# A change to a kernel

A Trainium2 kernel in raw Bass. Each change is traced through the code before it is run; then its result is given, and at the end why.

## The inputs

From the reference program:

~~~python
kernel_name = 'mk_gnn_preln_d4_gnn_r32_9e9c52'
~~~

The reference program's inputs, by name, type and shape:

~~~text
x: float32 [3125, 32]
src: int32 [103125]
dst: int32 [103125]
edge_attr_2: float32 [103125, 2]
edge_attr_3: float32 [103125, 3]
L0_gnn_w: float32 [4, 32, 32]
L0_gnn_fc_w: float32 [1, 64]
L0_gnn_fc_b: float32 [1]
L0_gnn_bias: float32 [32]
L1_gnn_W1_l: float32 [32, 64]
L1_gnn_b1: float32 [64]
L1_gnn_W1_r: float32 [32, 64]
L1_gnn_W2_l: float32 [64, 32]
L1_gnn_b2: float32 [32]
L1_gnn_W2_r: float32 [64, 32]
L2_gnn_g: float32 [32, 96]
L2_gnn_mu: float32 [3, 2]
L2_gnn_sigma: float32 [3, 2]
L2_gnn_root: float32 [32, 32]
L2_gnn_bias: float32 [32]
L3_gnn_stn1_w: float32 [125, 1, 64]
L3_gnn_stn1_b: float32 [64]
L3_gnn_stn2_w: float32 [125, 64, 64]
L3_gnn_stn2_b: float32 [64]
L3_gnn_stn3_w: float32 [64, 64]
L3_gnn_stn3_b: float32 [64]
L3_gnn_stn4_w: float32 [64, 3]
L3_gnn_stn4_b: float32 [3]
L3_gnn_conv_w: float32 [125, 32, 32]
L3_gnn_conv_b: float32 [32]
~~~

## The kernel

This version passes the check below. Parts that the changes do not touch are left out, as marked.

~~~python
from contextlib import ExitStack
import concourse.bass as bass
from concourse import mybir
F32 = mybir.dt.float32
I32 = mybir.dt.int32
BF16 = mybir.dt.bfloat16
ALU = mybir.AluOpType
ACT = mybir.ActivationFunctionType
AX = mybir.AxisListType
P = 128
N = 3125
E = 103125
NB = -(-N // P)
NP = NB * P
NH = NB + 1
HB = 13
STEPS = E // (HB * P) + 1
# ... lines 18 to 21 left out
TB = 32
GROUP = 16
HI = NB * 8
WIDE = NP // 4
# ... lines 26 to 30 left out
        self.name, self.chunk, self.words, self.blocks = name, chunk, words, blocks
        self.block_tiles = block_tiles
        self.pairs, self.odd = divmod(blocks, 2)
        self.turns = (self.pairs + self.odd, self.pairs)
# ... lines 35 to 46 left out
    def step(self, ins):
        ins.then_inc(self.sem, 1)
        self.n += 1
        self.eng.wait_ge(self.sem, self.n)
# ... lines 51 to 77 left out
def stage_setup(nc, g, ins):
    R = g.R
    with ExitStack() as c:
        sb = lambda name, shape, dt: c.enter_context(nc.sbuf_tensor(name, shape, dt))
# ... lines 82 to 98 left out
        copied = sem("su_copied")
# ... lines 100 to 162 left out
def stage_histogram(nc, g):
    keys = ("src",)
    k, two = g.R.key, range(2)
    with ExitStack() as c:
        sb = lambda name, shape, dt: c.enter_context(nc.sbuf_tensor(name, shape, dt))
# ... lines 168 to 175 left out
        with nc.Block() as block:
# ... lines 177 to 184 left out
            def _(dve):
# ... lines 186 to 193 left out
                def half(step, slot):
                    cols = bass.ds(step * HB, HB)
# ... lines 196 to 217 left out
        sb = lambda name, shape, dt: c.enter_context(nc.sbuf_tensor(f"{name}_{o.name}", shape, dt))
# ... lines 219 to 265 left out
def stage_sort(nc, g, o):
    W = o.words
    A = W - 1
    with ExitStack() as c:
        sb = lambda name, shape, dt: c.enter_context(nc.sbuf_tensor(f"so_{o.name}_{name}", shape, dt))
        ps = lambda name, shape: c.enter_context(nc.psum_tensor(f"so_{o.name}_{name}", shape, F32))
# ... lines 272 to 301 left out
        with nc.Block() as block:
# ... lines 303 to 322 left out
            def _(dve):
                ch = Chain(dve, steps)
                def digits(step, b, turn, first):
                    cols = bass.ds(step * HB, HB)
# ... lines 327 to 341 left out
                def places(step, b, turn, first):
                    cols = bass.ds(step * HB, HB)
# ... lines 344 to 432 left out
def stage_spread(nc, g, name, rows, width, marks, to, scattered=None, by_word=False):
    o = g.R
    per = o.chunks // P
    with ExitStack() as c:
        sb = lambda nm, shape: c.enter_context(nc.sbuf_tensor(f"{name}_{nm}", shape, F32))
        ps = lambda nm, shape: c.enter_context(nc.psum_tensor(f"{name}_{nm}", shape, F32))
        keep, marked = sb("keep", [P, per]), sb("marked", [P, per, width])
        if by_word:
            words = sb("spread", [P, width, per])
            spread, to_v, from_v = words.rearrange("p w f -> p f w"), to.rearrange("w (p f) -> p w f", p=P), words[:]
        else:
            spread = sb("spread", [P, per, width])
            to_v, from_v = to.rearrange("(p f) w -> p (f w)", p=P), spread[:].rearrange("p f w -> p (f w)")
        whole, ends, goes_on = sb("whole", [P, 1]), sb("ends", [P, width]), sb("goes_on", [P, width])
        goes_on_t, held_t, before = sb("goes_on_t", [width, P]), sb("held_t", [width, P + 1]), sb("before", [P, width])
# ... lines 448 to 451 left out
        loaded, steps, parts, turned, held, back, spreads, stored = (
# ... lines 453 to 492 left out
def collect_rows(pool, o, sums, to, got, blocks=range(NB)):
# ... lines 494 to 497 left out
def stage_collect(nc, g, name, o, sums, to, ahead=None):
# ... lines 499 to 507 left out
def stage_dense(nc, g, name, src, k, width, dst, weight_parts, collect=None):
    per = P // k
# ... lines 510 to 513 left out
    blocks = lambda q: min(per, NB - q * per)
    with ExitStack() as c:
        sb = lambda nm, shape, dt=F32: c.enter_context(nc.sbuf_tensor(f"{name}_{nm}", shape, dt))
        sem = lambda nm: new_sem(nc, c, f"{name}_{nm}")
        wide = sb("wide", [per * k, per * width])
        cols = sb("cols", [per * k, groups, P])
        ps_t = [c.enter_context(nc.psum_tensor(f"{name}_ps_t{i}", [per * k, wave, P], F32)) for i in range(RING)]
        ps_o = [c.enter_context(nc.psum_tensor(f"{name}_ps_o{i}", [P, wave, per * width], F32)) for i in range(RING)]
        zeroed, loaded, turned, copied, done, taken = (
            sem(n) for n in ("zeroed", "loaded", "turned", "copied", "done", "taken"))
        with nc.Block() as block:
# ... lines 525 to 553 left out
            def _(pe):
# ... lines 555 to 573 left out
                pe.wait_ge(loaded, 16 * per * len(weight_parts))
# ... lines 575 to 579 left out
            def _(act):
                for n, qs in enumerate(waves):
# ... lines 582 to 588 left out
                    last.then_inc(copied, 1)
# ... lines 590 to 604 left out
        sb = lambda nm, shape: c.enter_context(nc.sbuf_tensor(f"{name}_{nm}", shape, F32))
# ... lines 606 to 609 left out
def stage_attention_inputs(nc, g, ins):
    with ExitStack() as c:
        sb = lambda name, shape, dt=F32: c.enter_context(nc.sbuf_tensor(name, shape, dt))
# ... lines 613 to 618 left out
        with nc.Block() as block:
# ... lines 620 to 623 left out
            def _(sp):
                sp.dma_start(w[:], ins["L0_gnn_w"].rearrange("h f o -> f h o")).then_inc(loaded, 16)
                sp.dma_start(fc[:], ins["L0_gnn_fc_w"].to_broadcast([F, 2 * F])).then_inc(loaded, 16)
                sp.dma_start(g.fc_b[:], ins["L0_gnn_fc_b"].rearrange("(a b) -> a b", a=1).to_broadcast([P, 1])).then_inc(loaded, 16)
# ... lines 628 to 638 left out
def stage_attention_tables(nc, g, ins):
    with ExitStack() as c:
        sb = lambda name, shape, dt=F32: c.enter_context(nc.sbuf_tensor(name, shape, dt))
# ... lines 642 to 644 left out
        steps, made, stored = sem("a1_steps"), sem("a1_made"), sem("a1_stored")
        with nc.Block() as block:
            @block.sync
            def _(sp):
                sp.wait_ge(made, 1)
# ... lines 650 to 652 left out
            def _(dve):
# ... lines 654 to 659 left out
                dve.sem_inc(made, 1)
def stage_attention_spline(nc, g, weights, sums64):
    o = g.R
    C8, S, V = o.per_tile, o.chunk, o.vb
    W, parts = 4 * (F + 1), V // P
    with ExitStack() as c:
        sb = lambda name, shape, dt=F32: c.enter_context(nc.sbuf_tensor(f"at_{name}", shape, dt))
# ... lines 667 to 670 left out
        near = [sb(f"near{b}", [P, C8]) for b in two]
# ... lines 672 to 677 left out
        spread = sb("spread", [P, TB, 4, C8])
        sums = sb("sums", [F + 1, 4, TB, C8])
        keep, upto = ([sb(f"{n}{b}", [4, V]) for b in two] for n in ("keep", "upto"))
        pair = [sb(f"pair{b}", [4, 2, V]) for b in two]
        line, fade = ([p[:, k, :] for p in pair] for k in two)
        both = sb("both", [F + 1, 4, 2, V])
        factor, decay = both[:, :, 0, :], both[:, :, 1, :]
        run = [sb(f"run{b}", [F + 1, 4, V]) for b in two]
        rows = [sb(f"rows{b}", [P, parts, W]) for b in two]
        bank = [c.enter_context(nc.psum_tensor(f"at_bank{k}", [P, 512], F32)) for k in range(8)]
# ... lines 688 to 696 left out
        factors_in, differences, exps, made, scanned, rows_turned, rows_copied, seen = (
            sem(n) for n in ("factors_in", "differences", "exps", "made", "scanned", "rows_turned", "rows_copied", "seen"))
        steps, taken, terms = sem("steps"), sem("taken"), sem("terms")
        turned, shifts, probs, turned_back, spreads, summed, copied = (
            sem(n) for n in ("turned", "shifts", "probs", "turned_back", "spreads", "summed", "copied"))
        rec_v = o.rec.rearrange("(p t) w -> p t w", p=P)
        sl = Spline(nc, c, g, "p_2", 64, 64, sums64, shared=(rec, far, F + 5, far_in, 16 * TB))
        outer_view = lambda k: bank[k][0:sl.K, :].rearrange("k (t f c) -> k t f c", f=sl.fin, c=sl.CR)
        sl.ps_outer = [[outer_view(2 * q + r) for r in two] for q in range(3)]
        sl.ps_out = bank[7][:, 0:V]
        sl.ps_by_chunk = bank[7][:, V:V + parts * sl.fout].rearrange("p (q o) -> p q o", o=sl.fout)
        lead, rest = range(2), range(2, sl.XS)
        with nc.Block() as block:
            @block.sync
            def _(sp):
                def load_rec(n, b):
                    sp.dma_start(rec[b][:], rec_v[:, bass.ds(n * TB, TB), :]).then_inc(rec_in[b], 16)
                def load_near(n, b):
                    sp.dma_start(near[b][:], g.near_rows[bass.ds(n * P, P), :]).then_inc(near_in[b], 16)
# ... lines 716 to 724 left out
                def factors(n, b, turn):
                    cols = bass.ds(n * V, V)
                    sp.wait_ge(top_out[b], turn * 16 + 32)
                    sp.dma_start(line[b].rearrange("h (t c) -> h t c", c=C8),
                                 g.top[bass.ds(n * P, P), :].rearrange("(t h) c -> h t c", h=4)).then_inc(line_in[b], 16)
                    sp.dma_start(keep[b][:], o.keep[cols].rearrange("(a v) -> a v", a=1).to_broadcast([4, V])).then_inc(line_in[b], 16)
                    sp.wait_ge(made, n + 1)
                    sp.dma_start(g.factor[:, :, cols], pair[b][:]).then_inc(factors_out[b], 16)
                    sp.wait_ge(factors_out[b], turn * 16 + 16)
                    sp.dma_start(both[:], g.factor[:, :, cols].unsqueeze(0).to_broadcast([F + 1, 4, 2, V])).then_inc(factors_in, 16)
# ... lines 735 to 743 left out
            def _(pool):
                def gather(i, b, reused=True):
# ... lines 746 to 750 left out
                    for t in range(TB):
                        pool.indirect_dma_start(out=far[b][:, t, :], out_offset=None, in_=g.att_table[:, :],
                                                in_offset=bass.IndirectOffsetOnAxis(ap=rec[b][:, t, 0:1], axis=0)).then_inc(far_in[b], 16)
# ... lines 754 to 761 left out
            def _(pe):
# ... lines 763 to 767 left out
                def turn_rows(n, b):
                    pe.wait_ge(scanned, n + 1)
# ... lines 770 to 776 left out
                def one(n, b, first=False):
# ... lines 778 to 788 left out
                    pe.wait_ge(copied, n + 1)
# ... lines 790 to 808 left out
            def _(dve):
                dve.sem_inc(shifts, 1)
                ch = Chain(dve, steps)
                def join(n, b, first):
                    dve.wait_ge(factors_in, n * 16 + 16)
                    dve.wait_ge(copied, n + 2)
# ... lines 815 to 823 left out
                    dve.sem_inc(scanned, 1)
                def factors(n, b, turn):
# ... lines 826 to 833 left out
                    nc.vector.tensor_mul(fade[b], fade[b], keep[b][:]).then_inc(made, 1)
# ... lines 835 to 837 left out
                def one(n, b, turn, first=False, second=False):
# ... lines 839 to 845 left out
                    nc.vector.tensor_sub(shifted[:], leaky[:], top[b][:].unsqueeze(2).to_broadcast([P, C8, S])).then_inc(shifts, 1)
# ... lines 847 to 850 left out
                    nc.vector.tensor_mul(spread[:], ps_prob.unsqueeze(3).to_broadcast([P, TB, 4, C8]),
                                         o.mask[:].unsqueeze(1).unsqueeze(1).to_broadcast([P, TB, 4, C8])).then_inc(spreads, 1)
# ... lines 853 to 869 left out
            def _(act):
                sl.begin_scalar(act)
                act.sem_inc(copied, 1)
# ... lines 873 to 877 left out
                def store_rows(n, b, turn):
                    act.wait_ge(rows_turned, n + 2)
                    act.wait_ge(rows_out[b], turn * 16 + 16)
                    nc.scalar.copy(rows[b][:], ps_rows).then_inc(rows_copied, 1)
                    act.wait_ge(rows_copied, n + 2)
                    act.dma_start(g.att_sums[bass.ds(n * V, V), :].rearrange("(q p) w -> p q w", p=P), rows[b][:]).then_inc(rows_out[b], 16)
                def one(n, b, turn, first=False):
                    act.wait_ge(far_in[b], turn * (16 * TB) + 16 * TB)
                    act.wait_ge(turned, n + 1)
                    nc.scalar.copy(term[:], far[b][:, :, F + 1:F + 5]).then_inc(terms, 1)
# ... lines 888 to 890 left out
                    act.dma_start(g.top[bass.ds(n * P, P), :], top[b][:]).then_inc(top_out[b], 16)
                    act.wait_ge(summed, n + 2)
                    if not first:
                        act.wait_ge(scanned, n)
# ... lines 895 to 897 left out
                    last.then_inc(copied, 1)
# ... lines 899 to 913 left out
                store_rows(o.blocks - 1, (o.blocks - 1) % 2, (o.blocks - 1) // 2)
                sl.store_rows(act, o.blocks - 1)
                sl.end_scalar(act)
                for b in two:
                    act.wait_ge(rows_out[b], 16 * o.turns[b] + 16)
                    act.wait_ge(top_out[b], 16 * o.turns[b] + 16)
def stage_attention_mean(nc, g, got, normed):
    with ExitStack() as c:
        weight = c.enter_context(nc.sbuf_tensor("am_weight", [P, NB, 4], F32))
        steps = new_sem(nc, c, "am_steps")
        with nc.Block() as block:
            @block.vector
            def _(dve):
# ... lines 927 to 930 left out
                ch.step(nc.vector.scalar_tensor_tensor(weight[:], g.degree[g.R.key][:, 0:NB].unsqueeze(2).to_broadcast([P, NB, 4]), 1.0,
                                                       weight[:], ALU.min, ALU.mult))
                ch.step(nc.vector.tensor_mul(normed[:].rearrange("p b (h f) -> p b h f", f=F), v[:, :, :, 0:F],
                                             weight[:].unsqueeze(3).to_broadcast([P, NB, 4, F])))
class Spline:
    def __init__(self, nc, c, g, name, fin, fout, sums, near=None, shared=None):
        o = g.R
        self.nc, self.g, self.o, self.fin, self.fout, self.sums = nc, g, o, fin, fout, sums
        self.near, self.shared = near, shared
        self.C8, self.V = o.per_tile, o.vb
        self.G = P // fout if fin > 1 else 1
        self.RG = 2 if shared is not None else 1
# ... lines 943 to 953 stand in the diff
        sb = lambda nm, shape, dt=F32: c.enter_context(nc.sbuf_tensor(f"{name}_{nm}", shape, dt))
        sem = lambda nm: new_sem(nc, c, f"{name}_{nm}")
        K, J, C8, V = self.K, self.J, self.C8, self.V
        self.w = sb("w", [K, J, fout])
        if shared is None:
            self.rec = [sb(f"rec{b}", [P, TB, o.words], I32) for b in range(self.bufs)]
            self.far, self.col = [sb(f"far{b}", [P, TB, width]) for b in range(self.bufs)], 0
            self.loaded, self.loads = [sem(f"loaded{b}") for b in range(self.bufs)], 16 * (1 + (near is not None))
# ... lines 962 to 968 stand in the diff
        self.basis = [sb(f"basis{k}", [P, self.HT, K]) for k in range(2)]
        self.third = sb("third", [P, TB, 5]) if fin == 1 else None
# ... lines 971 to 978 stand in the diff
            self.gathered = [rows_sem(nc, f"{name}_gathered{b}") for b in range(self.bufs)]
        self.const, self.keep_in, self.out = sem("const"), sem("keep_in"), sem("out")
        self.shifts, self.positions, self.bases, self.spreads = sem("shifts"), sem("positions"), sem("bases"), sem("spreads")
        self.products, self.outers, self.made, self.scanned = sem("products"), sem("outers"), sem("made"), sem("scanned")
        self.turned, self.copied, self.seen = sem("turned"), sem("copied"), sem("seen")
        self.rec_v = o.rec.rearrange("(p t) w -> p t w", p=P)
        self.keep_v = o.keep.rearrange("(a v) -> a v", a=1)
    def banks(self, c, name):
        ps = lambda nm, shape: c.enter_context(self.nc.psum_tensor(f"{name}_{nm}", shape, F32))
        if self.fin > 1:
            self.ps_outer = [[ps(f"ps_outer{k}{r}", [self.K, self.BT, self.fin, self.CR]) for r in range(self.RG)] for k in range(3)]
        else:
# ... lines 991 to 997 stand in the diff
    def begin_sync(self, sp, weights):
        sp.dma_start(self.w[:], weights).then_inc(self.const, 16)
    def load(self, sp, m, b):
        sp.dma_start(self.rec[b][:], self.rec_v[:, bass.ds(m * TB, TB), :]).then_inc(self.loaded[b], 16)
        if self.near is not None:
            sp.dma_start(self.shift[b][:], self.near[bass.ds(m * self.V, self.V), :].rearrange("(t c) d -> c t d", c=self.C8)).then_inc(self.loaded[b], 16)
    def begin_vector(self, dve, ch):
        nc = self.nc
        ends = 3.0e38
        for k, (lo, hi) in enumerate(((ends, 0.0), (-ends, 0.0), (0.0, 0.0), (0.0, -ends), (0.0, ends))):
            nc.vector.memset(self.lows[:, k:k + 1], float(k - 1))
            nc.vector.memset(self.highs[:, k:k + 1], float(k + 1))
            nc.vector.memset(self.floor[:, k:k + 1], lo)
            nc.vector.memset(self.roof[:, k:k + 1], hi)
        ch.step(nc.vector.memset(self.carry[:], 0.0))
        ch.step(nc.vector.tensor_copy(self.fold[:], self.g.ident[0:self.M, 0:self.fout]))
        for k in range(1, self.G):
            ch.step(nc.vector.tensor_add(self.fold[:], self.fold[:], self.g.ident[0:self.M, k * self.fout:(k + 1) * self.fout]))
        if self.RG > 1:
            ch.step(nc.vector.tensor_copy(self.mask[:], self.o.mask[:, 0:self.CR]))
            for r in range(1, self.RG):
                ch.step(nc.vector.tensor_add(self.mask[:], self.mask[:], self.o.mask[:, r * self.CR:(r + 1) * self.CR]))
        dve.sem_inc(self.scanned, 1)
        dve.sem_inc(self.positions, 1)
        dve.sem_inc(self.spreads, 1)
    def points(self, dve, ch, m, b, turn, first=False):
        nc, far = self.nc, self.far[b]
        dve.wait_ge(self.loaded[b], turn * self.loads + self.loads)
        pseudo = self.rec[b][:, :, 1:4].bitcast(F32)
        if self.near is not None:
            dve.wait_ge(self.shifts, m + 1)
            dve.wait_ge(self.gathered[b], turn * (16 * TB) + 16 * TB)
            ch.step(nc.vector.tensor_add(self.pos[:], pseudo, far[:, :, self.fin:self.fin + 3]))
            nc.vector.tensor_sub(self.pos[:], self.pos[:], self.ps_shift[:]).then_inc(self.positions, 1)
            dve.wait_ge(self.positions, m + 2)
            ch.step(nc.vector.tensor_scalar(self.pos[:], self.pos[:], 0.0, 1.0, ALU.max, ALU.min))
            ch.step(nc.vector.tensor_scalar(self.pos[:], self.pos[:], 4.0, None, ALU.mult))
        else:
            ch.step(nc.vector.tensor_scalar(self.pos[:], pseudo, 4.0, None, ALU.mult))
            if self.shared is not None:
                dve.sem_inc(self.positions, 1)
        b5, b55, b255 = [P, TB * 3, 5], [P, TB, 5, 5], [P, self.HT, 25, 5]
        wide = lambda ap: ap.unsqueeze(1).to_broadcast(b5)
        x = self.pos[:].rearrange("p t d -> p (t d)").unsqueeze(2).to_broadcast(b5)
        up, down = self.up, self.down
        ch.put(nc.vector.tensor_sub(up[:], x, wide(self.lows[:])))
        ch.step(nc.vector.tensor_sub(down[:], wide(self.highs[:]), x))
        ch.put(nc.vector.tensor_tensor(up[:], up[:], wide(self.floor[:]), ALU.max))
        ch.step(nc.vector.tensor_tensor(down[:], down[:], wide(self.roof[:]), ALU.max))
        ch.step(nc.vector.tensor_tensor(up[:], up[:], down[:], ALU.min))
        v = up[:].rearrange("p (t d) k -> p t d k", d=3)
        if self.fin > 1:
            ch.step(nc.vector.tensor_mul(self.pair[:].rearrange("p t (a b) -> p t a b", a=5),
                                         v[:, :, 0, :].unsqueeze(3).to_broadcast(b55), v[:, :, 1, :].unsqueeze(2).to_broadcast(b55)))
        for k in range(2):
            if k == 1 or not first:
                dve.wait_ge(self.products, m * TB + (1 - (1 - k) * self.HT))
            ts = slice(k * self.HT, (k + 1) * self.HT)
            if self.fin > 1:
                nc.vector.tensor_mul(self.basis[k][:].rearrange("p t (a b) -> p t a b", b=5),
                                     self.pair[:, ts, :].unsqueeze(3).to_broadcast(b255),
                                     v[:, ts, 2, :].unsqueeze(2).to_broadcast(b255)).then_inc(self.bases, 1)
            else:
                nc.vector.tensor_mul(self.basis[k][:].rearrange("p t (a b) -> p t a b", a=5),
                                     v[:, ts, 0, :].unsqueeze(3).to_broadcast([P, self.HT, 5, 5]),
                                     v[:, ts, 1, :].unsqueeze(2).to_broadcast([P, self.HT, 5, 5])).then_inc(self.bases, 1)
        if self.fin == 1:
            ch.step(nc.vector.tensor_scalar(far[:, :, 0], self.rec[b][:, :, 0], float(N), None, ALU.is_lt))
            ch.step(nc.vector.tensor_mul(self.third[:], v[:, :, 2, :], far[:].to_broadcast([P, TB, 5])))
    def spread(self, dve, m, b, steps):
        nc = self.nc
        bx = [P, self.XT, self.J, self.CR]
        for s in steps:
            if s >= 2:
                dve.wait_ge(self.products, m * TB + ((s - 1) * self.XT + 1))
# ... lines 1073 to 1086 stand in the diff
        pe.sem_inc(self.made, 1)
        pe.sem_inc(self.turned, 1)
    def near_shifts(self, pe, m, b, turn):
        pe.wait_ge(self.loaded[b], turn * self.loads + self.loads)
# ... lines 1091 to 1097 stand in the diff
                pe.wait_ge(self.bases, m * 2 + (t // self.HT + 1))
            if t % self.XT == 0:
                pe.wait_ge(self.spreads, m * self.XS + (t // self.XT + 2))
            if self.fin == 1 and t == 0:
                pe.wait_ge(self.outers, m + 1)
            if third is not None and t == 2 * self.BT:
                pe.wait_ge(*third)
            basis, rows = self.basis[t // self.HT], self.spread_to[(t // self.XT) % 2]
            for r in range(self.RG):
                part = slice(r * self.KR, (r + 1) * self.KR)
                if self.fin == 1:
# ... lines 1109 to 1134 stand in the diff
            else:
# ... lines 1136 to 1149 stand in the diff
                cols = slice(k * self.bank * self.C8, (k * self.bank + bank.shape[1]) * self.C8)
                last = self.nc.scalar.copy(self.outer[:, :, cols].rearrange("k f (t c) -> k t f c", c=self.C8), bank[:])
            last.then_inc(self.outers, 1)
# ... lines 1153 to 1172 stand in the diff
        sl.banks(c, name)
        steps, taken = new_sem(nc, c, f"{name}_steps"), new_sem(nc, c, f"{name}_taken")
# ... lines 1175 to 1180 stand in the diff
                sl.begin_sync(sp, weights)
                for b in ring:
                    sl.load(sp, b, b)
                with sp.Fori(1, turns) as i:
                    for b in ring:
                        sp.wait_ge(sl.spreads, i * (R * sl.XS) + ((b - R + 1) * sl.XS + 1))
                        sl.load(sp, i * R + b, b)
                for n in range(turns * R, o.blocks):
                    sp.wait_ge(sl.spreads, (n - R + 1) * sl.XS + 1)
                    sl.load(sp, n, n % R)
            @block.gpsimd
            def _(pool):
                def gather(i, b):
                    pool.wait_ge(sl.loaded[b], i * sl.loads + sl.loads)
                    pool.sem_inc(taken, 1)
                    for t in range(TB):
                        pool.indirect_dma_start(out=sl.far[b][:, t, :], out_offset=None, in_=table[:, :],
                                                in_offset=bass.IndirectOffsetOnAxis(ap=sl.rec[b][:, t, 0:1], axis=0)).then_inc(sl.gathered[b], 16)
                with pool.Fori(0, turns) as i:
                    for b in ring:
                        gather(i, b)
                for n in range(turns * R, o.blocks):
                    gather(n // R, n % R)
            @block.vector
            def _(dve):
# ... lines 1206 to 1253 stand in the diff
        sl = Spline(nc, c, g, name, fin, fout, sums)
        sl.banks(c, name)
        steps, near_made = new_sem(nc, c, f"{name}_steps"), new_sem(nc, c, f"{name}_near_made")
        o, two = g.R, range(2)
        first, rest = range(min(2, sl.XS)), range(2, sl.XS)
        with nc.Block() as block:
            @block.gpsimd
            def _(pool):
                pool.wait_ge(near_made, 1)
                scatter_rows(pool, o, g.near, g.near_marks, scattered)
            @block.sync
            def _(sp):
                sl.begin_sync(sp, weights)
# ... lines 1267 to 1271 left out
                with sp.Fori(1, o.pairs) as i:
# ... lines 1273 to 1277 left out
            def _(dve):
                ch = Chain(dve, steps)
                def following(n, b, turn):
                    sl.points(dve, ch, n, b, turn)
                    sl.spread(dve, n, b, first)
                    sl.scan(dve, ch, n - 1)
                    sl.spread(dve, n, b, rest)
                nc.vector.tensor_copy(g.near[:, :, 4], g.node_id[:])
                nc.vector.tensor_scalar(g.near[:, :, 0:4], g.att[:, :, 0:4], g.fc_b[:], None, ALU.add).then_inc(near_made, 1)
# ... lines 1287 to 1317 left out
def stage_adjacency(nc, g, collect):
# ... lines 1319 to 1321 left out
    SET = 4
    sets = GROUP // SET
    cut = 16
    with ExitStack() as c:
        sb = lambda name, shape, dt: c.enter_context(nc.sbuf_tensor(f"ad_{name}", shape, dt))
# ... lines 1327 to 1345 left out
        with nc.Block() as block:
# ... lines 1347 to 1351 left out
            def _(sp):
# ... lines 1353 to 1359 left out
                with sp.Fori(0, groups // 2) as i:
                    for b in two:
# ... lines 1362 to 1364 left out
                        sp.dma_start(g.adjacent[bass.ds(n * P, P), :], by_chunk[b][:].rearrange("p k l -> p (k l)")).then_inc(stored[b], 16)
# ... lines 1366 to 1369 left out
            def _(dve):
# ... lines 1371 to 1379 left out
                def one_hots(n, b):
                    cols = bass.ds(n * GROUP, GROUP)
# ... lines 1382 to 1431 left out
            def _(act):
                def copy_sets(n, b, first=False):
                    if not first:
                        act.wait_ge(turned, n * 2 - 2)
                    for k in range(sets):
                        act.wait_ge(counted, n * sets + (k + 1))
                        cols = slice(k * SET * o.per_tile, (k + 1) * SET * o.per_tile)
                        nc.scalar.copy(counts[b][:, :, cols].rearrange("p k (j c) -> p j k c", c=o.per_tile),
                                       ps_set[k % 2][:, :, 0:HI].rearrange("p j (k c) -> p j k c", c=o.per_tile)).then_inc(taken, 1)
                def evacuate(n, b, turn):
                    act.wait_ge(turned, n * 2 + 2)
                    act.wait_ge(stored[b], turn * 16 + 16)
                    nc.scalar.copy(by_chunk[b][:, cut:NB, :], ps_half[1][:, 0:NB - cut, :]).then_inc(out_high, 1)
# ... lines 1445 to 1460 left out
def stage_neighbours(nc, g, name, table, to, beside=None, degree=None, held=(), collect=None, scatter=None):
# ... lines 1462 to 1465 left out
    W, BANK = 3 * F + 1, 512
# ... lines 1467 to 1470 left out
    with ExitStack() as c:
        sb = lambda nm, shape, dt=F32: c.enter_context(nc.sbuf_tensor(f"{name}_{nm}", shape, dt))
# ... lines 1473 to 1475 left out
        rows = work[:, 0:groups * F].rearrange("p (n f) -> p n f", f=F)
        rest = work[:, groups * F:(groups + most) * F].rearrange("p (n f) -> p n f", f=F)
        sums = work[0:W, :]
        parts = sb("parts", [P, groups, W + 1], BF16)
# ... lines 1480 to 1488 left out
        collected = rows_sem(nc, f"{name}_collected") if collect is not None else None
        with nc.Block() as block:
            @block.gpsimd
            def _(pool):
                for k, (at, end) in enumerate(waves):
                    for n in range(at, end):
                        pool.indirect_dma_start(out=rows[:, n, :], out_offset=None, in_=table[:, :],
                                                in_offset=bass.IndirectOffsetOnAxis(ap=g.chunk_node[:, n:n + 1], axis=0)).then_inc(gathered[k], 16)
# ... lines 1497 to 1509 left out
            def _(dve):
# ... lines 1511 to 1518 left out
                for n, (at, end) in enumerate(waves):
                    here, left = rows[:, at:end, :], rest[:, 0:end - at, :]
                    part = [parts[:, at:end, k * F:(k + 1) * F] for k in range(3)]
# ... lines 1522 to 1530 left out
                for k in range(1, banks, 2):
                    cols = slice(k * BANK, min((k + 1) * BANK, NP))
                    dve.wait_ge(done, k + 1)
                    nc.vector.tensor_copy(sums[:, cols], ps_sum[k][0:W, 0:cols.stop - cols.start]).then_inc(copied_d, 1)
# ... lines 1535 to 1547 left out
            def _(pe):
                wave = 0
                for n in range(groups):
# ... lines 1551 to 1562 left out
                    for k in range(banks):
                        cols = slice(k * BANK, min((k + 1) * BANK, NP))
# ... lines 1565 to 1581 left out
            def _(act):
                if extra:
                    extra.scalar(act)
                for k in range(0, banks, 2):
                    cols = slice(k * BANK, min((k + 1) * BANK, NP))
                    act.wait_ge(done, k + 1)
                    nc.scalar.copy(sums[:, cols], ps_sum[k][0:W, 0:cols.stop - cols.start]).then_inc(copied_a, 1)
class EdgeWeights:
# ... lines 1590 to 1592 left out
        sb = lambda nm, shape, dt=F32: c.enter_context(nc.sbuf_tensor(f"ew_{nm}", shape, dt))
# ... lines 1594 to 1602 left out
        last = (STEPS - 1) * HB
        for _, tile, width, value in self.edges:
            self.nc.vector.memset(tile[:, last * width:], value).then_inc(self.filled, 1)
    def load(self, sp):
        for name, tile, width, _ in self.edges:
            load_edges(sp, tile, self.ins[name], width, self.edges_in)
        sp.wait_ge(self.filled, len(self.edges))
        for name, tile, width, _ in self.edges:
            load_last_edges(sp, tile, self.ins[name], width, self.edges_in)
        for to, view in ((self.mu, self.mu_in), (self.scale, self.sigma_in)):
            sp.dma_start(to[:].rearrange("p k d -> p (k d)"),
                         view.rearrange("k d -> (k d)").unsqueeze(0).to_broadcast([P, 6])).then_inc(self.loaded, 16)
# ... lines 1615 to 1640 left out
def stage_messages(nc, g, name, table, to):
# ... lines 1642 to 1644 left out
    with ExitStack() as c:
        sb = lambda nm, shape, dt=F32: c.enter_context(nc.sbuf_tensor(f"{name}_{nm}", shape, dt))
        ps = lambda nm, shape: c.enter_context(nc.psum_tensor(f"{name}_{nm}", shape, F32))
# ... lines 1648 to 1655 left out
        sums, turned_rows = sb("sums", [P, WIDE]), sb("turned_rows", [P, chunks, P])
# ... lines 1657 to 1659 left out
        iotas, steps, indexed, mixes, ready, summed, all_in, copied, turned, out, stored, taken = (
            sem(n) for n in ("iotas", "steps", "indexed", "mixes", "ready", "summed", "all_in", "copied", "turned", "out", "stored", "taken"))
        with nc.Block() as block:
# ... lines 1663 to 1673 left out
            def _(dve):
# ... lines 1675 to 1681 left out
                def mix(step, b, turn):
                    cols = bass.ds(step * HB, HB)
# ... lines 1684 to 1722 left out
            def _(pe):
# ... lines 1724 to 1737 left out
                for q in range(chunks):
                    cols = min(P, WIDE - q * P)
# ... lines 1740 to 1759 left out
def stage_nodes(nc, g, name, rows, work, stores=(), collect=None, ahead=None):
# ... lines 1761 to 1795 left out
def layers(nc, g, ins, out):
# ... lines 1797 to 1809 left out
    c, sb = scope()
    with c:
        g.near, g.fc_b = sb("l0_near", [P, NB, 5]), sb("l0_fc_b", [P, 1])
# ... lines 1813 to 1828 left out
    with c0:
        g.into = sb0("into", [P, NB, F])
        c, sb = scope()
        with c:
# ... lines 1833 to 1837 left out
            held = HeldCounts(nc, c1, g, "held", range(g.R.tiles // GROUP)[4::5][:14])
# ... lines 1839 to 1897 left out
        c, sb = scope()
# ... lines 1899 to 1927 left out
def build(nc, ins, out):
    g = Shared()
    g.R = Order("r", 16, 4, 37, TB)
    with ExitStack() as c:
        dram = lambda name, shape, dt=F32: nc.dram_tensor(name, shape, dt, kind="Internal").ap()
        sb = lambda name, shape, dt=F32: c.enter_context(nc.sbuf_tensor(name, shape, dt))
# ... lines 1934 to 1945 left out
        V = g.R.chunks
# ... lines 1947 to 1958 left out
        g.R.mask_t = sb("mask_t", [g.R.per_tile, P])
        g.iota_row, g.pidx, g.minus_pidx = sb("iota_row", [P, P]), sb("pidx", [P, 1]), sb("minus_pidx", [P, 1])
        g.ident, g.below, g.before = sb("ident", [P, P]), sb("below", [P, P]), sb("before", [P, P])
# ... lines 1962 to 1972 left out
        with ExitStack() as cs:
            sbs = lambda name, shape, dt=F32: cs.enter_context(nc.sbuf_tensor(name, shape, dt))
            cols = STEPS * HB
# ... lines 1976 to 2009 left out
~~~

## The check

Each version is built for the chip and then run in the instruction-level simulator with its race detector on. The run must end, and the outputs must be finite and agree with the reference within bounds. A version can fail by a data race, a semaphore race, a deadlock, NaN or inf, wrong values, a read of memory that it has not written, or a refusal by the build. The simulator fills memory that was never written with NaN and refuses most reads of bytes that still belong to an earlier tile.

## Change 1, to the kernel above

~~~diff
--- before.py
+++ after.py
@@ -943,11 +943,13 @@
         self.CR, self.KR = self.C8 // self.RG, P // self.RG
         self.M = self.G * fout
         self.K, self.J = (125, fin) if fin > 1 else (25, 5)
-        self.parts = self.V // P
+        self.per = 2 if near is not None else 1
+        self.W = self.per * self.V
+        self.parts = self.W // P
         self.XT = 4 if fin > 1 else TB
         self.XS = TB // self.XT
         self.HT = TB // 2
-        self.bufs = 3 if near is not None else 2
+        self.bufs = 4 if near is not None else 2
         self.BT = 512 // (fin * self.CR) if fin > 1 else 1
         self.copies = TB // self.BT * self.RG
         width = fin + 3 if near is not None else fin
@@ -962,7 +964,7 @@
         else:
             self.rec, self.far, self.col, self.loaded, self.loads = shared
         self.shift = [sb(f"shift{b}", [C8, TB, 3]) for b in range(self.bufs)] if near is not None else []
-        self.keep = sb("keep", [self.M, V])
+        self.keep = sb("keep", [self.M, self.W])
         self.pos = sb("pos", [P, TB, 3])
         self.up, self.down = sb("up", [P, TB * 3, 5]), sb("down", [P, TB * 3, 5])
         self.pair = sb("pair", [P, TB, 25]) if fin > 1 else None
@@ -971,8 +973,8 @@
         self.lows, self.highs, self.floor, self.roof = (sb(n, [P, 5]) for n in ("lows", "highs", "floor", "roof"))
         self.spread_to = [sb(f"spread{k}", [P, self.XT, J, self.CR]) for k in range(2 if fin > 1 else 1)]
         self.mask = sb("mask", [P, self.CR]) if self.RG > 1 else o.mask
-        self.outer = sb("outer", [K, J, V])
-        self.run, self.carry = sb("run", [self.M, V]), sb("carry", [self.M, 1])
+        self.outer = sb("outer", [K, J, self.W])
+        self.run, self.carry = sb("run", [self.M, self.W]), sb("carry", [self.M, 1])
         self.fold = sb("fold", [self.M, fout])
         self.rows = sb("rows", [P, self.parts, fout])
         if near is not None:
@@ -991,7 +993,7 @@
             self.bank = 512 // (self.J * self.C8)
             self.ps_outer = [ps(f"ps_outer{k}", [self.K, min(self.bank, TB - t), self.J, self.C8])
                              for k, t in enumerate(range(0, TB, self.bank))]
-        self.ps_out = ps("ps_out", [self.M, self.V])
+        self.ps_out = ps("ps_out", [self.M, self.W])
         self.ps_by_chunk = ps("ps_by_chunk", [P, self.parts, self.fout])
         if self.near is not None:
             self.ps_shift = ps("ps_shift", [P, TB, 3])
@@ -1073,14 +1075,15 @@
             rows = self.third[:] if self.fin == 1 else self.far[b][:, s * self.XT:(s + 1) * self.XT, self.col:self.col + self.fin]
             nc.vector.tensor_mul(self.spread_to[s % 2][:], rows.unsqueeze(3).to_broadcast(bx),
                                  self.mask[:].unsqueeze(1).unsqueeze(1).to_broadcast(bx)).then_inc(self.spreads, 1)
-    def scan(self, dve, ch, m):
-        nc = self.nc
+    def scan(self, dve, ch, m, width=None):
+        nc, width = self.nc, width or self.W
         dve.wait_ge(self.made, m + 2)
         dve.wait_ge(self.keep_in, m * 16 + 16)
         dve.wait_ge(self.turned, m + 1)
-        nc.vector.tensor_tensor_scan(self.run[:], self.keep[:], self.ps_out[:], self.carry[:], ALU.mult, ALU.add).then_inc(self.scanned, 1)
+        nc.vector.tensor_tensor_scan(self.run[:, 0:width], self.keep[:, 0:width], self.ps_out[:, 0:width], self.carry[:],
+                                     ALU.mult, ALU.add).then_inc(self.scanned, 1)
         dve.wait_ge(self.scanned, m + 2)
-        ch.step(nc.vector.tensor_copy(self.carry[:], self.run[:, self.V - 1:self.V]))
+        ch.step(nc.vector.tensor_copy(self.carry[:], self.run[:, width - 1:width]))
     def begin_tensor(self, pe):
         pe.wait_ge(self.const, 16)
         pe.sem_inc(self.products, 1)
@@ -1091,7 +1094,7 @@
         pe.wait_ge(self.positions, m + 1)
         self.nc.tensor.matmul(self.ps_shift[:].rearrange("p t d -> p (t d)"), self.o.mask_t[:],
                               self.shift[b][:].rearrange("c t d -> c (t d)"), start=True, stop=True).then_inc(self.shifts, 1)
-    def outer_products(self, pe, m, third=None):
+    def outer_products(self, pe, m, third=None, behind=False):
         ring = len(self.ps_outer)
         for t in range(TB):
             if t % self.HT == 0:
@@ -1109,26 +1112,31 @@
                     to = self.ps_outer[t // self.bank][:, t % self.bank, :, :]
                 else:
                     q = t // self.BT
+                    if behind and t % self.BT == 0 and q < ring:
+                        held = (TB // self.BT - 1 - q) // ring * ring + q
+                        pe.wait_ge(self.outers, (m - 1) * self.copies + (held * self.RG + r + 2))
                     if t % self.BT == 0 and q >= ring:
                         pe.wait_ge(self.outers, m * self.copies + ((q - ring) * self.RG + r + 2))
                     to = self.ps_outer[q % ring][r][:, t % self.BT, :, :]
                 last = self.nc.tensor.matmul(to.rearrange("k f c -> k (f c)"), basis[part, t % self.HT, :],
                                              rows[part, t % self.XT, :, :].rearrange("p f c -> p (f c)"), start=True, stop=True)
             last.then_inc(self.products, 1)
-    def through_weights(self, pe, m):
-        pe.wait_ge(self.outers, m + 2 if self.fin == 1 else m * self.copies + (self.copies + 1))
+    def through_weights(self, pe, m, blocks=None):
+        blocks = blocks or self.per
+        width = blocks * self.V
+        pe.wait_ge(self.outers, m + 2 if self.fin == 1 else m * (self.per * self.copies) + (blocks * self.copies + 1))
         pe.wait_ge(self.scanned, m + 1)
         if self.shared is not None:
             pe.wait_ge(self.copied, m + 1)
         for f in range(self.J):
-            to = self.ps_out[f % self.G * self.fout:(f % self.G + 1) * self.fout, :]
-            last = self.nc.tensor.matmul(to, self.w[:, f, :], self.outer[:, f, :], start=(f < self.G), stop=(f >= self.J - self.G))
+            to = self.ps_out[f % self.G * self.fout:(f % self.G + 1) * self.fout, 0:width]
+            last = self.nc.tensor.matmul(to, self.w[:, f, :], self.outer[:, f, 0:width], start=(f < self.G), stop=(f >= self.J - self.G))
         last.then_inc(self.made, 1)
-    def turn(self, pe, m):
+    def turn(self, pe, m, blocks=None):
         pe.wait_ge(self.scanned, m + 2)
         pe.wait_ge(self.copied, m + 1)
         pe.sem_inc(self.seen, 1)
-        for q in range(self.parts):
+        for q in range((blocks or self.per) * self.V // P):
             of = self.run[:, q * P:(q + 1) * P]
             if self.G == 1:
                 last = self.nc.tensor.transpose(self.ps_by_chunk[:, q, :], of, self.g.ident[0:self.fout, 0:self.fout])
@@ -1136,14 +1144,17 @@
                 last = self.nc.tensor.matmul(self.ps_by_chunk[:, q, :], of, self.fold[:], start=True, stop=True)
         last.then_inc(self.turned, 1)
     def load_marks(self, act, m):
-        act.dma_start(self.keep[:], self.keep_v[:, bass.ds(m * self.V, self.V)].to_broadcast([self.M, self.V])).then_inc(self.keep_in, 16)
+        act.dma_start(self.keep[:], self.keep_v[:, bass.ds(m * self.W, self.W)].to_broadcast([self.M, self.W])).then_inc(self.keep_in, 16)
     def begin_scalar(self, act):
         self.load_marks(act, 0)
         act.sem_inc(self.outers, 1)
         act.sem_inc(self.copied, 1)
         act.sem_inc(self.out, 16)
-    def copy_products(self, act, m):
-        act.wait_ge(self.made, m + 1)
+    def copy_products(self, act, m, part=0, pair=None):
+        if self.per == 1:
+            act.wait_ge(self.made, m + 1)
+        elif part == 0:
+            act.wait_ge(self.made, pair + 1)
         if self.fin == 1:
             act.wait_ge(self.products, m * TB + (TB + 1))
             for k, bank in enumerate(self.ps_outer):
@@ -1153,20 +1164,23 @@
             return
         for q in range(TB // self.BT):
             act.wait_ge(self.products, m * TB + (q * self.BT + self.BT + 1))
-            cols = slice(q * self.BT * self.C8, (q + 1) * self.BT * self.C8)
+            cols = slice(part * self.V + q * self.BT * self.C8, part * self.V + (q + 1) * self.BT * self.C8)
             to = self.outer[:, :, cols].rearrange("k f (t r c) -> k t f r c", r=self.RG, c=self.CR)
             for r in range(self.RG):
                 self.nc.scalar.copy(to[:, :, :, r, :], self.ps_outer[q % len(self.ps_outer)][r][:]).then_inc(self.outers, 1)
-    def store_rows(self, act, m):
+    def store_rows(self, act, m, blocks=None):
+        parts = (blocks or self.per) * self.V // P
         act.wait_ge(self.turned, m + 2)
         act.wait_ge(self.out, m * 16 + 16)
-        self.nc.scalar.copy(self.rows[:], self.ps_by_chunk[:]).then_inc(self.copied, 1)
+        self.nc.scalar.copy(self.rows[:, 0:parts, :], self.ps_by_chunk[:, 0:parts, :]).then_inc(self.copied, 1)
         act.wait_ge(self.copied, m + 2)
-        act.dma_start(self.sums[bass.ds(m * self.V, self.V), :].rearrange("(q p) w -> p q w", p=P), self.rows[:]).then_inc(self.out, 16)
-        self.load_marks(act, m + 1)
+        act.dma_start(self.sums[bass.ds(m * self.W, parts * P), :].rearrange("(q p) w -> p q w", p=P), self.rows[:, 0:parts, :]).then_inc(self.out, 16)
+        if blocks is None:
+            self.load_marks(act, m + 1)
     def end_scalar(self, act):
-        act.wait_ge(self.out, 16 * self.o.blocks + 16)
-        act.wait_ge(self.keep_in, 16 * self.o.blocks + 16)
+        stores = -(-self.o.blocks // self.per)
+        act.wait_ge(self.out, 16 * stores + 16)
+        act.wait_ge(self.keep_in, 16 * stores + (16 if self.per == 1 else 0))
 def stage_spline_gathered(nc, g, name, weights, fin, fout, sums, table, near):
     with ExitStack() as c:
         sl = Spline(nc, c, g, name, fin, fout, sums, near=near)
@@ -1175,6 +1189,7 @@
         o, ring = g.R, range(sl.bufs)
         R = sl.bufs
         turns, rest = divmod(o.blocks, R)
+        assert rest == 1 and R % 2 == 0
         with nc.Block() as block:
             @block.sync
             def _(sp):
@@ -1206,48 +1221,47 @@
                 ch = Chain(dve, steps)
                 first, rest_of = range(2), range(2, sl.XS)
                 sl.begin_vector(dve, ch)
+                def following(n, b, turn, pair=None):
+                    sl.points(dve, ch, n, b, turn)
+                    sl.spread(dve, n, b, first)
+                    if pair is not None:
+                        sl.scan(dve, ch, pair)
+                    sl.spread(dve, n, b, rest_of)
                 sl.points(dve, ch, 0, 0, 0, first=True)
                 sl.spread(dve, 0, 0, range(sl.XS))
-                sl.points(dve, ch, 1, 1, 0)
-                sl.spread(dve, 1, 1, first)
-                sl.scan(dve, ch, 0)
-                sl.spread(dve, 1, 1, rest_of)
-                def following(n, b, turn):
-                    sl.points(dve, ch, n, b, turn)
-                    sl.spread(dve, n, b, first)
-                    sl.scan(dve, ch, n - 1)
-                    sl.spread(dve, n, b, rest_of)
-                following(2, 2, 0)
+                following(1, 1, 0)
+                following(2, 2, 0, 0)
+                following(3, 3, 0)
                 with dve.Fori(1, turns) as i:
                     ch.restart()
                     for b in ring:
-                        following(i * R + b, b, i)
+                        following(i * R + b, b, i, i * (R // 2) + (b // 2 - 1) if b % 2 == 0 else None)
                 ch.restart()
-                for n in range(turns * R, o.blocks):
-                    following(n, n % R, n // R)
-                sl.scan(dve, ch, o.blocks - 1)
+                following(o.blocks - 1, 0, turns, o.blocks // 2 - 1)
+                sl.scan(dve, ch, o.blocks // 2, sl.V)
             @block.tensor
             def _(pe):
                 sl.begin_tensor(pe)
                 sl.near_shifts(pe, 0, 0, 0)
-                def step(n, nxt, turn):
-                    sl.outer_products(pe, n)
-                    if nxt is not None:
-                        sl.near_shifts(pe, n + 1, nxt, turn)
-                    sl.through_weights(pe, n)
-                    sl.turn(pe, n)
-                step(0, 1, 0)
-                with pe.Fori(0, turns - 1) as i:
+                with pe.Fori(0, turns) as i:
                     for b in ring:
-                        step(i * R + (b + 1), (b + 2) % R, i + (b + 2) // R)
-                for n in range((turns - 1) * R + 1, o.blocks):
-                    step(n, (n + 1) % R if n + 1 < o.blocks else None, (n + 1) // R)
+                        sl.outer_products(pe, i * R + b, behind=b % 2 == 1)
+                        sl.near_shifts(pe, i * R + (b + 1), (b + 1) % R, i + (b + 1) // R)
+                        if b % 2 == 1:
+                            sl.through_weights(pe, i * (R // 2) + b // 2)
+                            sl.turn(pe, i * (R // 2) + b // 2)
+                sl.outer_products(pe, o.blocks - 1)
+                sl.through_weights(pe, o.blocks // 2, blocks=1)
+                sl.turn(pe, o.blocks // 2, blocks=1)
             @block.scalar
             def _(act):
                 sl.begin_scalar(act)
-                with act.Fori(0, o.blocks) as n:
-                    sl.copy_products(act, n)
-                    sl.store_rows(act, n)
+                with act.Fori(0, o.blocks // 2) as u:
+                    for part in range(2):
+                        sl.copy_products(act, u * 2 + part, part, u)
+                    sl.store_rows(act, u)
+                sl.copy_products(act, o.blocks - 1, 0, o.blocks // 2)
+                sl.store_rows(act, o.blocks // 2, blocks=1)
                 sl.end_scalar(act)
 def stage_spline_ones(nc, g, name, weights, fin, fout, sums, scattered):
     with ExitStack() as c:
~~~

### Trace

1. The diff in order.
   - `__init__`: `per` is 2 with `near`, else 1; `W = per*V`; `parts` comes from W; `bufs` goes 3 to 4, so rec, far, shift, loaded and gathered each gain one.
   - SBUF `keep`, `outer`, `run` and `rows` widen, as do PSUM `ps_out` and `ps_by_chunk`.
   - `scan` takes `width`. `outer_products` gets `behind`, a wait on `outers`. `through_weights`, `turn` and `store_rows` take `blocks`. `load_marks` moves W columns. `copy_products` takes `part` and `pair`. `end_scalar` counts stores.
   - `stage_spline_gathered`: an assert, and new DVE, PE and ACT loops working by pairs of blocks.

2. Constants. `Order("r", 16, 4, 37, TB)` gives 37 blocks; per_tile is 8, so V = 32*8 = 256 and W = 512. `divmod(37, 4)` = (9, 1), so the assert holds. XS = 8, HT = 16. The fin of the gathered call is left out. With fin 32, BT = 2, copies = 16 and the ring is 3.

3. PSUM shapes. `ps_out` is [M, 512] fp32, which is 2048 bytes, exactly one bank; the matmul in `through_weights` writes 512 columns, the largest that the Trainium skill's PSUM page allows to one matmul. The G groups write different partition ranges. With fout 32 those are partitions 0-31, 32-63, 64-95 and 96-127, different quadrants, so one `start` does not clear the others' bits. `ps_by_chunk` is 4*32*4 = 512 bytes. With three outer banks, one for `ps_out`, one for `ps_by_chunk` and one for `ps_shift`, six of eight are used.

4. Loads into four buffers. SP waits for `spreads` at i*32 + ((b-3)*8+1). For i=1, b=0 that is 9: block 0 has finished its eight spreads (initial 1 + 8). For n=36 it is 33*8+1 = 265, block 32 complete, and buffer 0 is that block's. Spread of a block follows its `points`, which waited for `shifts` and `gathered`, so the PE read of `shift[b]` and the gather's read of `rec[b]` are over too.

5. PE ring between blocks of a pair. Could outer(1) overwrite a bank that ACT has not copied from block 0? For q=0, held = 15//3*3+0 = 15, wait 0*16+15+2 = 17, all 16 copies. For q=1, held = 14//3*3+1 = 13, wait 15. For q=2, held = 13//3*3+2 = 14, wait 16. These are the last users of banks 0, 1 and 2. For q=3 the older wait is 16+(0+2) = 18, copy 0 of block 1. Even blocks come after `through_weights`, which waits for every copy of the pair. Block 36 follows pair 17's. The ring holds.

6. `through_weights` counts. Pair 0: 0*32+33, after 1+32 copies. Pair 17: 544+33 = 577 = 1+36*16. Last, blocks=1: 18*32+17 = 593 = 1+37*16. Exact.

7. WAR on `outer`. ACT part 0 of pair u waits `made` u+1; `made` starts at 1, so that is through(u-1). Part 1 needs none: it writes columns 256-511, whose last reader was also through(u-1). The last call, `copy_products(36, 0, 18)`, waits for 19, which is through(17).

8. DVE pairing. Prologue: block 0, block 1, block 2 with scan(0), block 3. Loop i=1: b=0 is block 4 with pair 2-1 = 1; b=2 is block 6 with pair 2. i=8: block 32 with 15, block 34 with 16. Then `following(36, 0, 9, 17)` and scan(18, 256). Every pair 0..18 is scanned once.

9. Is there a cycle? PE at the end of pair 0: outer(1), near_shifts(2), through(0), turn(0). turn(0) waits `scanned` 2, from scan(0) inside block 2. DVE reaches it after points(2), which needs `shifts` 3, given by near_shifts(2) before through(0), and `products` 65, given by outer(1). The first two spreads wait for nothing. scan(0) needs `made` 2, which is through(0). ACT needs `turned` 2 before store_rows(0), and outer(2) follows turn(0). At the tail, near_shifts(36) waits `positions` 37, given by points(35), which raises it to 1+36 = 37. No cycle.

10. DVE ordering where a scan no longer stands between blocks. Does points(n+1) overwrite `up` while block n's basis multiply reads it? The spread of s=7 waits `products` n*32+25, past t=16, and PE passed `bases` for both halves to get there. `spread_to[0]` is overwritten only after points waited for `products` (n+1)*32+1. `ps_shift` is rewritten only after `positions` n+2. Each is ordered by a semaphore.

11. Scan and turn. scan(m) rewrites `run` after `turned` m+1; through(m) rewrites `ps_out` after `scanned` m+1; `carry` comes from column 511, or 255 at the end. turn(m) rewrites `ps_by_chunk` after `copied` m+1. The last turn writes q=0,1 only and the last store copies `0:parts` = 0:2, so nothing unwritten is read.

12. Marks and stores. Loads of `keep` are one at the start plus u=0..17, so 19 and 304; `end_scalar` waits 16*19+0 = 304; scan(18) waits 18*16+16 = 304. `out` reaches 16+19*16 = 320, as waited. Load 18 reads columns 9216..9728; the single-width users' load 37 ends at 38*256 = 9728 too, so the bound does not move. The last store covers rows 9216..9472. load_marks(u+1) follows `turned` u+2, hence scan(u), so `keep` is free.

13. Other users of `Spline` (ones, attention): near is None, per = 1, W = V. `copy_products` takes the `made` wait of m+1; `through_weights` waits m*copies+copies+1 or m+2; `end_scalar` waits 16*37+16. All equal the old values.

14. Chain: `restart` is left out, but it still stands at the head of the loop and after it, with every step before it waited for.

15. SBUF. With fin 32, `outer` grows by 32*256*4 = 32768 bytes and far, rec and shift by 4480+512+384; keep, run and rows add 2.25 KiB. The stage then holds about 125 KiB: outer 64, far 17.5, basis 16, w 4, spread 8, the rest small. The attention stage's printed tiles (outer 64 KiB at fin 64, w 16, `both` 8, runs 8) form a heavy total beside it. What else is live around the gathered call is left out, so the total cannot be formed. This is the open risk.

16. Weighing. The semaphore counts meet at first, middle and last trips. The riskiest new access is outer(odd) writing a ring bank while ACT still drains the even block, closed by `pe.wait_ge(self.outers, (m - 1) * self.copies + (held * self.RG + r + 2))`. The remaining doubt is a refusal for space. The expectation is a pass.

Verdict before the run: it passes the check (chance of passing: 83 in 100).

### Result

The version passed the check. It also gave the right result on a Trainium2 chip.

## Why change 1 passed

A near version failed with a data race:

~~~text
PsumBankConflict: PSUM bank conflict (core 0): PE WRITE(p_3_ps_outer00) and the earlier Activation READ(p_3_ps_outer00) both use PSUM bank 0, partitions 0-31, and nothing orders them: the earlier instruction is Activation instruction #2417 and engine PE is only synchronized with Activation instructions through #2414.
Prior Instruction I-12016 : ACT TensorCopy wait:S[p_3_products]>=R[Activation_tmp_12013] out=[dt.float32@p_3_outer_set+240:[[16384, 125], [8, 2], [512, 32], [1, 8]]] in=[dt.float32@p_3_ps_outer00_set:[[512, 125], [1, 512]]]  update:S[p_3_outers]++1
[cut]
~~~

From that version to this one:

~~~diff
--- before.py
+++ after.py
@@ -1095,5 +1095,5 @@
         self.nc.tensor.matmul(self.ps_shift[:].rearrange("p t d -> p (t d)"), self.o.mask_t[:],
                               self.shift[b][:].rearrange("c t d -> c (t d)"), start=True, stop=True).then_inc(self.shifts, 1)
-    def outer_products(self, pe, m, third=None):
+    def outer_products(self, pe, m, third=None, behind=False):
         ring = len(self.ps_outer)
         for t in range(TB):
@@ -1113,4 +1113,7 @@
                 else:
                     q = t // self.BT
+                    if behind and t % self.BT == 0 and q < ring:
+                        held = (TB // self.BT - 1 - q) // ring * ring + q
+                        pe.wait_ge(self.outers, (m - 1) * self.copies + (held * self.RG + r + 2))
                     if t % self.BT == 0 and q >= ring:
                         pe.wait_ge(self.outers, m * self.copies + ((q - ring) * self.RG + r + 2))
@@ -1243,5 +1246,5 @@
                 with pe.Fori(0, turns) as i:
                     for b in ring:
-                        sl.outer_products(pe, i * R + b)
+                        sl.outer_products(pe, i * R + b, behind=b % 2 == 1)
                         sl.near_shifts(pe, i * R + (b + 1), (b + 1) % R, i + (b + 1) // R)
                         if b % 2 == 1:
~~~

The place most easily broken is the start of each odd block on PE. With `per` = 2, `through_weights`, which waits for every copy of its blocks, no longer stands between an even block's products and the odd block's. The odd block reuses the three `ps_outer` banks while ACT may still be copying them.

`pe.wait_ge(self.outers, (m - 1) * self.copies + (held * self.RG + r + 2))` closes this. For block 1 it waits for 17, 15 and 16 at q = 0, 1, 2, which covers copies 15, 13 and 14, the last readers of banks 0, 1 and 2.

The near version lacks that wait. Its message names a PE write of `p_3_ps_outer00` against the ACT copy with output offset 240 and row step 16384. The row step is 32*512, so fin is 32. The offset is 15*2*8, so this is copy q = 15 of an even block, and 15 % 3 = 0. The last `outers` wait before it, at q = 15, covers copy 12, three earlier. The message says the same: synchronized through #2414, reader #2417.

The deciding rule is in the message: two engines on one PSUM bank and partitions must be ordered. The Trainium skill's PSUM page says the same of a bank and quadrant. This version also gave the right result on the chip.

The trace in hindsight. The forecast was right. Step 5 decided it: its waits of 17, 15, 16 and then 18 recount exactly. Step 2 guessed fin 32 from a left-out call; the message's row step of 16384 confirms it. Step 3's fout 32 and part of step 15's sum rest on that same left-out call. Step 14 rests on the left-out `restart`, and step 15 could not total what else is live. The pass settles both doubts for this build.

To carry over. When a consumer step that waited for all copies moves to every second block, check the first trip round the PSUM ring in each block that no longer follows it. Compute which copy last read each bank and the semaphore value that proves it finished.
